# A change to a kernel

A Trainium2 kernel in raw Bass for eight cores. Each change is traced through the code before it is run; then its result is given, and at the end why.

## The inputs

The reference program's inputs, by name, type and shape, before any split over the cores:

~~~text
L0_attn_u: float32 [2, 1024, 128]
L0_attn_in_proj_w: float32 [776, 128]
L0_attn_conv1d_w: float32 [512, 1, 7]
L0_attn_conv1d_b: float32 [512]
L0_attn_dt_bias: float32 [4]
L0_attn_A_log: float32 [4]
L0_attn_D_w: float32 [4, 256]
L0_attn_D_b: float32 [4]
L0_attn_rms_w: float32 [256]
L0_attn_outproj_w: float32 [128, 256]
L0_ffn_ln1_w: float32 [4, 128]
L0_ffn_ln2_w: float32 [4, 128]
L0_ffn_wq: float32 [4, 128, 1024]
L0_ffn_wk: float32 [4, 128, 256]
L0_ffn_wv: float32 [4, 128, 256]
L0_ffn_wo: float32 [4, 1024, 128]
L0_ffn_wr: float32 [4, 128, 8]
L0_ffn_wg: float32 [4, 8, 128, 256]
L0_ffn_wu: float32 [4, 8, 128, 256]
L0_ffn_wd: float32 [4, 8, 256, 128]
~~~

## The kernel

This version passes the check below. Parts that the changes do not touch are left out, as marked.

~~~python
from contextlib import ExitStack
import numpy as np
import concourse.bass as bass
from concourse import mybir
F32 = mybir.dt.float32
F32R = mybir.dt.float32r
BF16 = mybir.dt.bfloat16
U32 = mybir.dt.uint32
ALU = mybir.AluOpType
ACT = mybir.ActivationFunctionType
AX = mybir.AxisListType
CORES = 8
P = 128
BATCH, SEQ, DM = 2, 1024, 128
SHARE = CORES // BATCH
OWN = SEQ // SHARE
OT = OWN // P
NT = SEQ // P
CW = 512
NCH = SEQ // CW
CT = CW // P
SH, SP, SN = 4, 64, 64
DI = SH * SP
TAPS = 7
PAD = TAPS // 2
CONV_ORDER = [0, 3, 1, 2]
CONV_PE = [3, 2]
RMS_EPS = 1e-5
NCHUNK = NT
NV = 2 * NCHUNK
LAYERS, NH, NKV, HD, FF, NE = 4, 16, 4, 64, 256, 8
LAST = LAYERS - 1
REP = NH // NKV
QW = REP * HD
WQKV = QW + P
WLAY = 2 + NE + NKV * HD
THETA, EPS = 10000.0, 1e-5
CLIP = 100.0
ROT = HD // 2
R_PROB, R_STAGE = 4, 3
LAG_RECIP, LAG_T, LAG_SPREAD, LAG_PV, LAG_O, LAG_DOWN = 1, 3, 3, 5, 6, 2
QUADS = [
# ... lines 43 to 46 left out
QUADS_LAST = [(0, 0), (1, 0), (0, 1), (1, 1), (2, 0), (2, 1), (3, 1), (3, 0)]
FIRST_HALVES = 2
OWN_QUERIES = {3: (0, 1), 4: (0,), 5: (1,)}
QUERY_SLOTS = 3
BLOCKS = list(dict.fromkeys((g, qt // CT) for g, qt in QUADS))
QKV_GROUPS = [(l, g) for l in range(LAST) for g, _ in BLOCKS] + [(LAST, g) for g in range(NKV)]
START = 71
GAP_LAST, GAP_HALVES, GAP_MOE = 12, 13, 16
POSITIONS = {
    ("qk_split", 0): -65, ("qk_split", 1): -40, ("norm", 0, 0): -14, ("tr", 0, 0): -12,
    ("qk", 0, 0, 0): (-11, 2, 3, 4), ("qk", 0, 2, 0): (-9, 2, 3, 4),
    ("qk", 0, 1, 0): (-6, 2, 3, 4), ("qk_split", 2): -5,
    ("qk", 1, 1, 0): (-4, 2, 4, 5), ("qk", 1, 2, 0): (-2, 2, 3, 4), ("v", 0): 0, ("qk_split", 3): 1,
    ("v", 1): 1, ("norm", 0, 1): 6, ("qk", 2, 0, 0): (6, 5, 8, 9), ("tr", 0, 1): 10,
    ("qk", 2, 1, 0): (15, 2, 8, 9), ("qk", 2, 2, 0): (17, 1, 7, 10), ("qk_split", 4): 22,
    ("wo", 0, 0): 23, ("qk", 3, 1, 0): (29, 2, 10, 11),
    ("qk", 3, 2, 0): (34, 2, 8, 9), ("qk_split", 5): 38, ("wo", 1, 0): 38,
    ("qk", 0, 0, 1): (41, 1, 8, 9), ("v", 2): 43, ("qk", 0, 1, 1): (46, 2, 8, 9),
    ("qk", 0, 2, 1): (48, 3, 11, 12), ("v", 3): 51, ("wo", 2, 0): 55, ("qk_split", 6): 57,
    ("qk", 1, 1, 1): (63, 2, 4, 5), ("qk", 1, 2, 1): (66, 2, 4, 5),
    ("qk", 2, 0, 1): (69, 3, 4, 6), ("wo", 3, 0): 71, ("norm", 1, 0): 74, ("qk_split", 7): 75,
    ("tr", 1, 0): 76, ("qk", 2, 1, 1): (78, 1, 4, 5), ("rt", 0): 81, ("qk", 2, 2, 1): (82, 1, 5, 6),
    ("wo", 0, 1): 86, ("qk", 3, 2, 1): (98, 1, 5, 6),
    ("qk", 3, 1, 1): (99, 1, 4, 5), ("wo", 1, 1): 103, ("gu_split", 0): 108, ("wo", 2, 1): 122,
    ("gu_split", 1): 123, ("wo", 3, 1): 135, ("norm", 1, 1): 136, ("tr", 1, 1): 139, ("rt", 1): 141,
}
POSITIONS_LAST = {
    ("qk_split", 0): -62, ("qk_split", 1): -60, ("norm", 0, 0): -25, ("tr", 0, 0): -22,
    ("qk", 0, 0, 0): (-21, 1, 5, 8), ("selh", 0): -14,
    ("qk", 0, 4, 0): (-12, 2, 4, 5), ("v", 0): -11, ("v", 1): -10, ("selx", 0): -9, ("norm", 0, 1): -8,
    ("qk", 1, 4, 0): (-8, 2, 5, 7), ("tr", 0, 1): -6, ("selh", 1): -4, ("qk", 0, 5, 0): (-3, 2, 4, 5),
    ("v", 2): -2, ("qk", 0, 0, 1): (0, 2, 5, 6), ("qk_split", 2): 3, ("selx", 1): 3,
    ("qk", 1, 5, 0): (7, 1, 4, 6), ("qk_split", 3): 8, ("v", 3): 11,
    ("qk", 2, 0, 0): (19, 2, 5, 6), ("qk", 2, 3, 0): (21, 2, 5, 6),
    ("qk", 2, 0, 1): (26, 2, 4, 5), ("qk", 3, 3, 0): (28, 1, 3, 4), ("gu_split", 0): 30,
    ("wo", 1, 0): 34, ("wo", 0, 0): 36, ("gu_split", 1): 37, ("wo", 2, 0): 47,
    ("wo", 3, 0): 49, ("norm", 1, 0): 50, ("tr", 1, 0): 54, ("rt", 0): 58,
}
POSITIONS_FIRST = {
    ("qk_split", 0): -57, ("norm", 0, 0): -30, ("x1", 1): -26, ("tr", 0, 0): -20,
    ("qk", 0, 0, 0): (-13, 2, 5, 6), ("qk_split", 1): -13, ("qk", 0, 2, 0): (-10, 1, 2, 6),
    ("qk", 0, 1, 0): (-9, 3, 4, 5), ("v", 1): -8, ("qk", 1, 1, 0): (-1, 3, 5, 6), ("qk_split", 2): 0,
    ("v", 0): 3, ("qk", 1, 2, 0): (5, 2, 3, 6), ("x1", 0): 6,
    ("qk", 2, 0, 0): (7, 1, 7, 9), ("qk", 2, 1, 0): (15, 1, 7, 8), ("qk", 2, 2, 0): (18, 3, 6, 9),
    ("qk_split", 3): 19, ("qk_split", 4): 20,
}
def make_schedule():
    slots, lags, first = [], {}, []
    def put(main=None):
        slots.append({"main": main, "side": None, "norm": None, "qk_split": None, "gu_split": None})
    for _ in range(START):
        put()
    for l in range(LAYERS):
        if l == LAST:
            for _ in range(GAP_LAST):
                put()
        first.append(len(slots))
        for n, (g, qt) in enumerate(QUADS_LAST if l == LAST else QUADS):
            if l == LAST and n == FIRST_HALVES:
                for _ in range(GAP_HALVES):
                    put()
            nk = (qt + 1) * CT if l == LAST else qt + 1
            for p in range(REP // 2):
                for hh in range(2):
                    put(("unit", l, g, qt, p, hh, nk))
        if l == LAST:
            for _ in range(GAP_MOE):
                put()
        experts = [(c, e) for c in range(1 if l == LAST else NCH) for e in range(NE)]
        for n, (c, e) in enumerate(experts):
            for fh in range(2):
                put(("gu", l, c, e, fh))
                if fh == 0 and 1 <= n < len(experts) - 1:
                    slots[-1]["gu_split"] = l * NCH * NE + n + 1
    for _ in range(10):
        put()
    def stand(k, field, what):
        assert slots[k][field] is None, (k, field, slots[k][field], what)
        slots[k][field] = what
    for l in range(LAYERS):
        own = {LAST: POSITIONS_LAST, 0: {**POSITIONS, **POSITIONS_FIRST}}
        for (kind, *rest), at in own.get(l, POSITIONS).items():
            at, *lag = at if isinstance(at, tuple) else (at,)
            k = first[l] + at
            if kind in ("qk_split", "gu_split"):
                stand(k, kind, l * len(BLOCKS) + rest[0] if kind == "qk_split" else l * NCH * NE + rest[0])
            elif kind == "norm":
                stand(k, "norm", (l, *rest))
            elif kind in ("x1", "selh", "selx"):
                stand(k, "side", (kind, *rest))
            else:
                ev = (kind, l, *rest)
                stand(k, "side", ev)
                if kind == "qk":
                    lags[ev] = lag
    return slots, lags
SLOTS, LAGS = make_schedule()
NS = len(SLOTS)
def numbered(what):
    found = [(k, what(s)) for k, s in enumerate(SLOTS) if what(s) is not None]
    return {thing: n for n, (_, thing) in enumerate(found)}, [k for k, _ in found]
def of_kind(field, kind):
    return lambda s: s[field] if s[field] and s[field][0] == kind else None
UNIT, UNIT_SLOT = numbered(of_kind("main", "unit"))
GU, GU_SLOT = numbered(of_kind("main", "gu"))
SIDE, SIDE_SLOT = numbered(lambda s: s["side"])
ITEM, ITEM_SLOT = numbered(of_kind("side", "qk"))
WO, WO_SLOT = numbered(of_kind("side", "wo"))
ROUTER, ROUTER_SLOT = numbered(of_kind("side", "rt"))
VALUES, _ = numbered(of_kind("side", "v"))
NORM, NORM_SLOT = numbered(lambda s: s["norm"])
GU_SPLIT, GU_SPLIT_SLOT = numbered(lambda s: s["gu_split"])
QK_SPLIT, QK_SPLIT_SLOT = numbered(lambda s: s["qk_split"])
UNITS, GUS, ITEMS = list(UNIT), list(GU), list(ITEM)
CHUNKS = [(n, part) for n, u in enumerate(UNITS) for part in range(2 if u[6] > CT else 1)]
CHUNK = {c: n for n, c in enumerate(CHUNKS)}
def last_chunk(n):
    return CHUNK.get((n, 1), CHUNK[n, 0])
def place_scores():
    used, places = [-1] * 4, []
    for n, u in enumerate(UNITS):
        sets = [(b,) for b in range(4)] if u[6] <= CT else [(0, 1), (2, 3)]
        banks = min(sets, key=lambda bs: (max(used[b] for b in bs), bs))
        places.append((banks[0], max(used[b] for b in banks)))
        for b in banks:
            used[b] = n
    return places
SCORES = place_scores()
def first_unit(l):
    return sum(u[1] < l for u in UNITS)
def first_gu(l):
    return sum(m[1] < l for m in GUS)
def out_of(n):
    _, l, g, qt, *_ = UNITS[n]
    return WO["wo", l, g, qt // CT if l < LAST else 0]
def tail(events, at, lag):
    return events[at - lag] if 0 <= at - lag < NS else None
def main_at(k, kind):
    m = SLOTS[k]["main"] if 0 <= k < NS else None
    return m if m and m[0] == kind else None
def side_at(k):
    return SLOTS[k]["side"] if 0 <= k < NS else None
def norm_at(k):
    return SLOTS[k]["norm"] if 0 <= k < NS else None
def items_at(k, stage):
    return [ev for ev in ITEMS if ITEM_SLOT[ITEM[ev]] + LAGS[ev][stage] == k]
def tiles_of(l, w, c):
    return OT if l == LAST and w == 1 else CT
def expert_width(l):
    return OWN if l == LAST else CW
def own_cols(what):
    halves = OWN_QUERIES[what]
    return slice(halves[0] * P, (halves[-1] + 1) * P)
def item_width(what):
    return 2 * P * len(OWN_QUERIES[what]) if what in OWN_QUERIES else CW
def query_slot(l, g, c):
    return g % 2 if l == LAST else (l * len(BLOCKS) + BLOCKS.index((g, c))) % QUERY_SLOTS
def qkv_of(ev):
    _, l, g, _, c = ev
    return l * len(BLOCKS) + (g if l == LAST else BLOCKS.index((g, c)))
def block_of(n):
    _, l, g, qt, *_ = UNITS[n]
    return ((l, g) if l == LAST else (l, BLOCKS.index((g, qt // CT)))), query_slot(l, g, qt // CT)
def scores_before(ev):
    _, l, g, what, c = ev
    if what == 0:
        done = [n for n, u in enumerate(UNITS) if u[1] < l and u[2] // 2 == g // 2]
    else:
        block = (l, g) if l == LAST else (l, BLOCKS.index((g, c)))
        done = [n for n in range(len(UNITS)) if block_of(n)[0] < block and block_of(n)[1] == query_slot(l, g, c)]
    return done[-1] + 1 if done else 0
def build(nc, u_tok, u_feat, w_in, conv_w, w_scan_out, rope, rope_own, mask_own, select_own, w_attn, w_o, w_layer,
          w_gate_up, w_down, out):
    with ExitStack() as ctx:
        def sb(name, shape, dt=F32):
            return ctx.enter_context(nc.sbuf_tensor(name, shape, dt))
        def sem(name):
            return ctx.enter_context(nc.semaphore(name))
# ... lines 225 to 242 left out
        wo = sb("wo", [P, 2, 2, DM])
# ... lines 244 to 247 left out
        k_hi = sb("k_hi", [P, NKV, SEQ], F32R)
        k_lo = sb("k_lo", [P, NKV, SEQ], F32R)
# ... lines 250 to 263 left out
        R_ROW = 32
# ... lines 265 to 269 left out
        top = sb("top", [P, NT, 8])
# ... lines 271 to 276 left out
        ARENA = 23040
# ... lines 278 to 298 left out
        ra = cut(2, CW)
        rb = cut(2, CW)
        SCAN_END = at[0]
# ... lines 302 to 306 left out
        SEQP = SEQ + 2 * PAD
# ... lines 308 to 357 left out
        ps_s = ctx.enter_context(nc.psum_tensor("ps_s", [P, 2, 2 * CW], F32))
        ps_t = ctx.enter_context(nc.psum_tensor("ps_t", [P, 2, CW], F32))
        ps_o = ctx.enter_context(nc.psum_tensor("ps_o", [P, 2, CW], F32))
        def bank(i):
            if i < 4:
                return ps_s[:, i // 2, (i % 2) * CW:(i % 2 + 1) * CW]
            return (ps_t if i < 6 else ps_o)[:, i % 2, :]
        side_bank = bank(7)
        def head_rows(j):
            return ps_o[:, 0, j % 2 * 2 * P:(j % 2 + 1) * 2 * P].rearrange("p (a n) -> p a n", a=2)
        ps_scores = ps_s[:, :, :].rearrange("p a b -> p (a b)")
        def score_pieces(n):
            nk = UNITS[n][6]
            return [(0, 2), (2, 5)] if nk == CT + 1 else [(k0, min(k0 + CT, nk)) for k0 in range(0, nk, CT)]
        def scores_of(n, lo, hi):
            at = SCORES[n][0] * CW + (2 * P if UNITS[n][6] == CT + 1 else 0)
            return ps_scores[:, at + lo:at + hi]
# ... lines 375 to 452 left out
        s_hi = sem("s_hi")
        s_lo = sem("s_lo")
# ... lines 455 to 478 left out
        def scan_unit(v):
            c, d = v // 2, v % 2
            return c, d, c if d == 0 else NT - 1 - c
        def c_cols(t, d):
            return c_pad[d * SN:(d + 1) * SN, t * P + 2 * d:t * P + 2 * d + P]
        def tiles_done(p):
            return slice(CT - 1 - p, CT + 1 + p, 2 * p + 1)
# ... lines 486 to 488 left out
        def heads(v):
            return v.rearrange("p (h e) -> p h e", h=SH)
        def item_of(buffer, ev):
            _, _, _, what, _ = ev
            place = buffer[:, ITEM[ev] % 2, 0:item_width(what)]
            return place.rearrange("p (a n) -> p a n", a=2) if what in OWN_QUERIES else place
        def item_table(ev, own, full):
            _, _, _, what, c = ev
            if what in OWN_QUERIES:
                return own[:, own_cols(what)].unsqueeze(1).to_broadcast([P, 2, item_width(what) // 2])
            return full[:, c * CW:(c + 1) * CW]
        def times_cosine(engine, ev):
            return engine.tensor_tensor(item_of(ra, ev), item_of(q_sb, ev), item_table(ev, cos_own, cos_t), ALU.mult)
        def times_sine(engine, ev):
            return engine.tensor_tensor(item_of(rb, ev), item_of(rb, ev), item_table(ev, sin_own, sin_t), ALU.mult)
        def high_parts(ev):
            _, l, g, what, c = ev
            b = query_slot(l, g, c)
            top, bottom = slice(0, HD), slice(HD, P)
            if what == 0:
                return [(k_hi[to, g + e, c * CW:(c + 1) * CW], lambda v, own=own: v[own])
                        for e, own in enumerate((top, bottom)) for to in (top, bottom)]
            if what not in OWN_QUERIES:
                return [(qs[rows, b, 2 * (what - 1) + h, :], lambda v, rows=rows: v[rows])
                        for h, rows in enumerate((top, bottom))]
            return [(qs[rows, b, 2 * pair + h, own_cols(what)], lambda v, rows=rows, pair=pair: v[rows, pair, :])
                    for h, rows in enumerate((top, bottom)) for pair in range(2)]
        def stream(l, w):
            return x_own if (l, w) == (LAST, 1) else x
        def clips_before(l, w, c):
            return NORM[l, w, c] - NCH
        N_RV = 13
        N_VAR = NT
        @block.sync
        def _(sp):
# ... lines 524 to 535 left out
            for n, part in enumerate(mask_parts):
                sp.dma_start(part, mask_own[:, n * OWN:(n + 1) * OWN]).then_inc(s_own, 16)
            def load_qkv(i):
                l, g = QKV_GROUPS[i]
                sp.dma_start(wqkv[:, i % 2, :], w_attn[l * NKV + g]).then_inc(s_wqkv[i % 2], 16)
            def load_wo(n):
                _, l, g, _ = list(WO)[n]
                sp.dma_start(wo[:, n % 2, :, :], w_o[l * NKV + g]).then_inc(s_wo[n % 2], 16)
            def load_layer(l):
                sp.dma_start(wlay[:, l % 2, :], w_layer[l]).then_inc(s_wl[l % 2], 16)
            def load_expert(j):
                sp.dma_start(w_stage[:, j % R_STAGE, :], w_gate_up[j // (NCH * NE) * NE + j % NE])\
                    .then_inc(s_we[j % R_STAGE], 16)
            def load_down(l):
                sp.dma_start(wd[:, :, :], w_down[l]).then_inc(s_wd, 16)
# ... lines 551 to 557 left out
            for k in range(NS):
                ev = side_at(k - 1)
                if ev and ev[0] == "qk":
                    i, w = ITEM[ev], item_width(ev[3])
                    sp.wait_ge(s_sf, SIDE[ev] + 1)
                    for n in range(P // ROT):
                        to, fr = slice(n * ROT, (n + 1) * ROT), slice((n ^ 1) * ROT, ((n ^ 1) + 1) * ROT)
                        sp.dma_start(rb[to, i % 2, 0:w], q_sb[fr, i % 2, 0:w]).then_inc(s_swap[i % 2], 16)
                i = SLOTS[k]["qk_split"]
                if i is not None and i + 2 < len(QKV_GROUPS):
# ... lines 568 to 591 left out
            def fill(ap, value):
                steps[0] += 1
                pool.memset(ap, value).then_inc(s_cstep, 1)
            def keep(ap, pattern, base, ch, fill_value):
                pool.affine_select(out=ap, in_=ap, compare_op=ALU.is_ge, fill=fill_value, base=base,
                                   pattern=pattern, channel_multiplier=ch).then_inc(s_const, 1)
# ... lines 598 to 624 left out
            def root(n, tiles=slice(0, NT)):
                pool.wait_ge(s_var, n + 1)
                pool.tensor_tensor(rstd[:, tiles], var[:, tiles], neg_half[:, tiles], ALU.pow).then_inc(s_pow, 1)
# ... lines 628 to 658 left out
            def add_expert(m):
                _, l, c, e, _ = GUS[m]
                yi, dst, tiles = m // 2, stream(l, 1), slice(c * CT, c * CT + tiles_of(l, 1, c))
                pool.wait_ge(s_yw, yi + 1)
                if e:
                    pool.wait_ge(s_ya, yi)
                else:
                    pool.wait_ge(s_clip, clips_before(l, 1, c) + 1)
                pool.tensor_tensor(dst[:, tiles, :], dst[:, tiles, :], y_sb[:, yi % 2, 0:tiles_of(l, 1, c), :], ALU.add)\
                    .then_inc(s_ya, 1)
# ... lines 669 to 677 left out
        def _(act):
# ... lines 679 to 690 left out
            act.activation(dt_l[:, :, :], dt_u[:, :, :], ACT.Ln).then_inc(s_dtl, 1)
            def silu(part):
                j, col, n = part
                cols = slice(col, col + n)
                if part in conv_pe:
                    i = conv_pe.index(part)
                    act.wait_ge(s_cpe, i + 1)
                    dst = c_pad[:, 1 + col:1 + col + n] if j == 3 else xbT[:, j, cols]
                    ins = act.activation(dst, bank(4 + i)[:, 0:n], ACT.Silu, bias=cb[:, j:j + 1])
                else:
                    act.wait_ge(s_conv, conv_dve.index(part) + 1)
                    ins = act.activation(xbT[:, j, cols], xbT[:, j, cols], ACT.Silu)
                ins.then_inc(s_silu, 1)
# ... lines 704 to 729 left out
            def skip(t):
                for h in range(SH):
                    ins = act.activation(y[:, t, h * SP:(h + 1) * SP], xb[:, t, h * SP:(h + 1) * SP], ACT.Copy,
                                         scale=d_t[:, t, h:h + 1])
                ins.then_inc(s_yi, 1)
            def tile_squares(p):
                act.wait_ge(s_yr, NT + 2 * p + 2)
                for t in range(NT)[tiles_done(p)]:
                    ins = act.activation(squares[:, t, :], y[:, t, :], ACT.Square, accum_out=ssq[:, t:t + 1])
                ins.then_inc(s_ssq, 1)
# ... lines 740 to 762 left out
            def side_out(ev):
# ... lines 764 to 776 left out
                if kind == "selh":
                    cols = slice(ev[1] * P, (ev[1] + 1) * P)
                    act.activation(own_T[:, cols], side_bank[:, 0:P], ACT.Copy, scale=wlay[:, LAST % 2, 0:1])\
                        .then_inc(s_oh, 1)
                    act.activation(own_hi[:, cols], side_bank[:, 0:P], ACT.Copy, scale=wlay[:, LAST % 2, 0:1])\
                        .then_inc(s_sf, 1)
                if kind in ("x1", "selx"):
# ... lines 784 to 786 left out
                if kind == "v":
                    act.activation(v_all[:, 2 * ev[2]:2 * ev[2] + 2, :],
                                   side_bank.rearrange("p (t n) -> p t n", t=2), ACT.Copy).then_inc(s_sf, 1)
                if kind == "qk":
                    n = ITEM[ev]
                    if n >= 2:
                        act.wait_ge(s_rs, n - 1)
                    w = item_width(ev[3])
                    act.activation(q_sb[:, n % 2, 0:w], side_bank[:, 0:w], ACT.Copy).then_inc(s_sf, 1)
            def high(ev):
                act.wait_ge(s_rs, ITEM[ev] + 1)
                if scores_before(ev):
                    act.wait_ge(s_s, scores_before(ev))
                for out_piece, piece in high_parts(ev):
                    ins = act.activation(out_piece, piece(item_of(ra, ev)), ACT.Copy)
                ins.then_inc(s_hi, 1)
            def transposed_out(n):
                quad, p, hh, nk = n // 4 % 2, UNITS[n][4], UNITS[n][5], UNITS[n][6]
                for part in range(2 if nk > CT else 1):
                    ch = CHUNK[n, part]
                    k0, k1 = part * CT, min(nk, part * CT + CT)
                    act.wait_ge(s_t, ch + 1)
                    if n // 4 >= 2:
                        act.wait_ge(s_pv, n // 4 - 1)
                    act.activation(prob_t[:, quad, p, hh, k0:k1, :],
                                   ps_t[:, ch % 2, 0:(k1 - k0) * P].rearrange("p (k n) -> p k n", n=P),
                                   ACT.Copy).then_inc(s_ev, 1)
            def spread_out(j):
                act.wait_ge(s_rt, j + 1)
                if j >= 2:
                    act.wait_ge(s_oe, j - 1)
                act.activation(r_out[:, j % 2, :, :], head_rows(j), ACT.Copy).then_inc(s_rw, 1)
            def exponentials(n):
                l, w = UNITS[n][1], UNITS[n][6] * P
                act.wait_ge(s_m, n + 1)
                if n >= R_PROB:
                    act.wait_ge(s_t, last_chunk(n - R_PROB) + 1)
                if l > 0 and n == first_unit(l) + 1:
                    act.wait_ge(s_dn, first_gu(l) // 2 - 1)
                if l > 0 and n == first_unit(l) + 2:
                    act.wait_ge(s_dn, first_gu(l) // 2)
                if l > 0 and n == first_unit(l) + 3:
                    act.wait_ge(s_ya, first_gu(l) // 2)
                act.activation(prob[:, n % R_PROB, 0:w], scores_of(n, 0, w), ACT.Exp,
                               bias=negmax[:, n % R_ROW:n % R_ROW + 1],
                               accum_out=rowsum[:, n % R_ROW:n % R_ROW + 1]).then_inc(s_e, 1)
            def gate(m):
                _, l, c, e, fh = GUS[m]
                n = expert_width(l)
                act.wait_ge(s_gu, m + 1)
                if m >= 2:
                    act.wait_ge(s_a, m - 1)
                if m < first_gu(l) + 2:
                    act.wait_ge(s_t, last_chunk(first_unit(l + 1) - R_PROB) + 1)
                act.activation(sg[:, m % 2, 0:n], bank(m % 2 * 2)[:, 0:n], ACT.Silu).then_inc(s_sg, 1)
# ... lines 842 to 854 left out
            def router_exp(ev):
                _, l, c = ev
                tiles = slice(c * CT, c * CT + tiles_of(l, 1, c))
                act.wait_ge(s_rv, ROUTER[ev] * N_RV + 1)
                act.activation(pe_[:, tiles, :], pe_[:, tiles, :], ACT.Exp).then_inc(s_re, 1)
            def qk_high(i):
                act.wait_ge(s_wqkv[i % 2], 16 * (i // 2 + 1))
                done = [ev for ev in ITEMS if qkv_of(ev) == i - 2]
                if done:
                    act.wait_ge(s_side, SIDE[done[-1]] + 1)
                ins = act.activation(wqk_hi[:, i % 2, 0:QW], wqkv[:, i % 2, 0:QW], ACT.Copy)
                if QKV_GROUPS[i][1] % 2 == 0:
                    ins = act.activation(wqk_hi[:, i % 2, QW:], wqkv[:, i % 2, QW:], ACT.Copy, scale=HD ** -0.5)
                ins.then_inc(s_qhi, 1)
            def expert_high(j):
                act.wait_ge(s_we[j % R_STAGE], 16 * (j // R_STAGE + 1))
                if j >= 2:
                    act.wait_ge(s_gu, 2 * (j - 1))
                act.activation(wg_hi[:, j % 2, :], w_stage[:, j % R_STAGE, :], ACT.Copy).then_inc(s_ghi, 1)
            act.wait_ge(s_own, 80)
            for n, part in enumerate(mask_parts):
                ins = act.activation(mask_b[:, n * OWN:(n + 1) * OWN], part, ACT.Copy)
            ins.then_inc(s_mask, 1)
            for k in range(NS):
                if side_at(k - 1):
                    side_out(side_at(k - 1))
                if SLOTS[k]["gu_split"] is not None:
                    expert_high(SLOTS[k]["gu_split"])
                if SLOTS[k]["qk_split"] is not None:
                    qk_high(SLOTS[k]["qk_split"])
                if main_at(k, "gu"):
                    gate(GU[main_at(k, "gu")])
                u = main_at(k - LAG_T, "unit")
                if u:
                    transposed_out(UNIT[u])
                for ev in items_at(k, 1):
                    high(ev)
                if main_at(k, "unit"):
                    exponentials(UNIT[main_at(k, "unit")])
                u = main_at(k - LAG_SPREAD, "unit")
                if u and UNIT[u] % 4 == 3:
                    spread_out(UNIT[u] // 4)
                if side_at(k - 2) and side_at(k - 2)[0] == "rt":
                    router_exp(side_at(k - 2))
                m = main_at(k - LAG_DOWN, "gu")
                if m and m[4] == 1:
                    weigh_expert(GU[m])
        @block.vector
        def _(dve):
            vs = [0]
            def step(ins):
                vs[0] += 1
                ins.then_inc(s_vs, 1)
                dve.wait_ge(s_vs, vs[0])
# ... lines 909 to 930 left out
            dve.scalar_tensor_tensor(out=dt_u[:, :, :], in0=dtr[:, :, :], scalar=-1.0, in1=dtr[:, :, :],
                                     op0=ALU.mult, op1=ALU.max).then_inc(s_mag, 1)
            dve.wait_ge(s_dte, 1)
            dve.tensor_scalar(dt_u[:, :, :], dt_e[:, :, :], 1.0, None, ALU.add).then_inc(s_one, 1)
# ... lines 935 to 955 left out
            dve.scalar_tensor_tensor(out=cum2[:, :, :], in0=flat_sums[0], scalar=-1.0, in1=flat_sums[1],
                                     op0=ALU.mult, op1=ALU.subtract).then_inc(s_cum2, 1)
            dve.tensor_tensor(exp_w[:, :, :], bank(7)[:, 2 * P:2 * P + NV * SH].rearrange("p (v h) -> p v h", h=SH),
                              ncum[:, :, :], ALU.add).then_inc(s_wexp, 1)
            dve.wait_ge(s_rhi, 1)
            dve.tensor_tensor(cum_rows[NV * SH:P, :], bank(7)[NV * SH:P, 3 * P:4 * P],
                              cum_rows[NV * SH:P, :].bitcast(F32), ALU.subtract).then_inc(s_rlo, 1)
            convolve(*conv_dve[4:6])
            dve.wait_ge(s_dd, 1)
# ... lines 965 to 969 left out
            def own_products(v):
                return bank(4 + v % 2).rearrange("p (a q e) -> p a q e", a=2, q=4)[:, :, 0:4:3, :]
            def by_pairs(ap):
                return ap.rearrange("p (a b e) -> p a b e", a=2, b=2)
# ... lines 974 to 997 left out
            def tile_variances(p):
                dve.wait_ge(s_ssq, p + 1)
                dve.tensor_scalar(var[:, tiles_done(p)], ssq[:, tiles_done(p)], 1.0 / DI, RMS_EPS, ALU.mult, ALU.add)\
                    .then_inc(s_var, 1)
            def gated(p):
                dve.wait_ge(s_pow, p + 1)
                dve.wait_ge(s_zs, NT // 2)
                for t in range(NT)[tiles_done(p)]:
                    ins = dve.scalar_tensor_tensor(out=y[:, t, :], in0=y[:, t, :], scalar=rstd[:, t:t + 1],
                                                   in1=gates[:, t, :], op0=ALU.mult, op1=ALU.mult)
                ins.then_inc(s_un, 1)
# ... lines 1009 to 1025 left out
            def moments(src, tiles):
                for t in range(NT)[tiles]:
                    step(dve.bn_stats(bn[:, t % 2, :], src[:, t, :]))
                    step(dve.bn_aggr(mean_var[:, t, :], bn[:, t % 2, :]))
                dve.tensor_scalar(var[:, tiles], mean_var[:, tiles, 1], EPS, None, ALU.add).then_inc(s_var, 1)
            def normalise(src, t):
                return dve.tensor_scalar(src[:, t, :], src[:, t, :], mean_var[:, t, 0:1], rstd[:, t:t + 1],
                                         ALU.subtract, ALU.mult)
# ... lines 1034 to 1048 left out
            def clip(src, tiles):
                clips[0] += 1
                dve.tensor_scalar(src[:, tiles, :], src[:, tiles, :], -CLIP, CLIP, ALU.max, ALU.min)\
                    .then_inc(s_clip, 1)
                dve.wait_ge(s_clip, clips[0])
            def norm_squares(l, w, c):
                src, n, q = stream(l, w), tiles_of(l, w, c), NORM[l, w, c]
                tiles = slice(c * CT, c * CT + n)
                if w:
                    dve.wait_ge(s_sf, SIDE["wo", l, NKV - 1, c] + 1)
                elif l:
                    dve.wait_ge(s_ya, GU["gu", l - 1, c, NE - 1, 1] // 2 + 1)
# ... lines 1061 to 1072 left out
            def norm_scale(l, w, c):
                src, n, q = stream(l, w), tiles_of(l, w, c), NORM[l, w, c]
                tiles = slice(c * CT, c * CT + n)
                dve.wait_ge(s_pow, N_VAR + q + 1)
                dve.tensor_tensor(hn[:, 0:n, :], src[:, tiles, :],
                                  rstd[:, tiles].unsqueeze(2).to_broadcast([P, n, DM]), ALU.mult).then_inc(s_hn, 1)
            def side_add(ev):
                _, l, g, c = ev
                dst, n = stream(l, 1), tiles_of(l, 1, c)
                dve.wait_ge(s_side, SIDE[ev] + 1)
                tiles = slice(c * CT, c * CT + n)
                dve.tensor_tensor(dst[:, tiles, :], side_bank[:, 0:n * P].rearrange("p (t d) -> p t d", t=n),
                                  dst[:, tiles, :], ALU.add).then_inc(s_sf, 1)
            def norm_low(ev):
                kind, i = ev[0], SIDE[ev]
                dve.wait_ge(s_sf, i + 1)
                if kind == "tr":
                    _, l, w, c = ev
                    cols = slice(c * CW, c * CW + tiles_of(l, w, c) * P)
                    dve.tensor_tensor(h_lo[:, cols], hT[:, cols], h_hi[:, cols].bitcast(F32), ALU.subtract)\
                        .then_inc(s_hl, 1)
                else:
                    cols = slice(ev[1] * P, (ev[1] + 1) * P)
                    dve.tensor_tensor(own_lo[:, cols], own_T[:, cols], own_hi[:, cols].bitcast(F32), ALU.subtract)\
                        .then_inc(s_ol, 1)
            def multiply(ev):
                i = ITEM[ev]
                dve.wait_ge(s_sf, SIDE[ev] + 1)
                if i >= 2:
                    dve.wait_ge(s_lo, i - 1)
                times_cosine(dve, ev).then_inc(s_rc, 1)
            def rotate(ev):
                i = ITEM[ev]
                dve.wait_ge(s_swap[i % 2], 64 * (i // 2 + 1))
                times_sine(dve, ev).then_inc(s_rp, 1)
                dve.wait_ge(s_rc, i + 1)
                dve.wait_ge(s_rp, i + 1)
                dve.tensor_tensor(item_of(ra, ev), item_of(ra, ev), item_of(rb, ev), ALU.add).then_inc(s_rs, 1)
            def low(ev):
                _, l, g, what, c = ev
                cols, b = slice(c * CW, (c + 1) * CW), query_slot(l, g, c)
                dve.wait_ge(s_hi, ITEM[ev] + 1)
                if what == 0:
                    for e in range(2):
                        own = slice(e * HD, (e + 1) * HD)
                        for to in (slice(0, HD), slice(HD, P)):
                            ins = dve.tensor_tensor(k_lo[to, g + e, cols], item_of(ra, ev)[own],
                                                    k_hi[own, g + e, cols].bitcast(F32), ALU.subtract)
                else:
                    for p in range(2) if what in OWN_QUERIES else (what - 1,):
                        src = item_of(ra, ev)[:, p, :] if what in OWN_QUERIES else item_of(ra, ev)
                        dst = own_cols(what) if what in OWN_QUERIES else slice(0, CW)
                        for h in range(2):
                            own, other = slice(h * HD, (h + 1) * HD), slice((1 - h) * HD, (2 - h) * HD)
                            ins = dve.tensor_tensor(qs[other, b, 2 * p + h, dst], src[own],
                                                    qs[own, b, 2 * p + h, dst].bitcast(F32), ALU.subtract)
                ins.then_inc(s_lo, 1)
            def maximum(n):
                dve.wait_ge(s_s, n + 1)
                dve.tensor_reduce(negmax[:, n % R_ROW:n % R_ROW + 1], scores_of(n, 0, UNITS[n][6] * P), AX.X, ALU.max,
                                  negate=True).then_inc(s_m, 1)
            def row_recips(j):
                dve.wait_ge(s_e, 4 * j + 4)
                col = 4 * j % R_ROW
                if j >= 1:
                    dve.wait_ge(s_rt, j)
                dve.reciprocal(rrow[:, 0:4], rowsum[:, col:col + 4]).then_inc(s_r, 1)
                dve.wait_ge(s_r, j + 1)
                dve.tensor_copy(r_wide[:, :].rearrange("p (h d) -> p h d", d=HD),
                                rrow[:, 0:4].unsqueeze(2).to_broadcast([P, 4, HD])).then_inc(s_w, 1)
            def quad_out(n):
                j = n // 4
                ring, col = out_of(n) % 2, UNITS[n][3] % CT * P
                dve.wait_ge(s_rw, j + 1)
                dve.wait_ge(s_pv, j + 1)
                if out_of(n) >= 2:
                    dve.wait_ge(s_side, SIDE[list(WO)[out_of(n) - 2]] + 1)
                dve.tensor_tensor(o_t[:, ring, :, col:col + P],
                                  head_rows(j), r_out[:, j % 2, :, :], ALU.mult).then_inc(s_oe, 1)
            def half(m):
                _, l, c, e, fh = GUS[m]
                n, yi = expert_width(l), m // 2
                dve.wait_ge(s_sg, m + 1)
                if yi >= 2:
                    dve.wait_ge(s_dn, yi - 1)
                if m < first_gu(l) + 4:
                    dve.wait_ge(s_t, last_chunk(first_unit(l + 1) - R_PROB + 1 + yi % 2) + 1)
                dve.tensor_tensor(a_t[:, yi % 2, fh, 0:n], sg[:, m % 2, 0:n], bank(m % 2 * 2 + 1)[:, 0:n], ALU.mult)\
                    .then_inc(s_a, 1)
            def router_first(ev):
                _, l, c = ev
                n = tiles_of(l, 1, c)
                tiles, i = slice(c * CT, c * CT + n), ROUTER[ev]
                logits = side_bank[:, 0:n * NE].rearrange("p (t e) -> p t e", e=NE)
                dve.wait_ge(s_side, SIDE[ev] + 1)
                dve.tensor_reduce(r1[:, tiles], logits, AX.X, ALU.max).then_inc(s_rmax, 1)
                dve.wait_ge(s_rmax, i + 1)
                dve.tensor_tensor(pe_[:, tiles, :], logits, r1[:, tiles].unsqueeze(2).to_broadcast([P, n, NE]),
                                  ALU.subtract).then_inc(s_rv, 1)
                dve.wait_ge(s_rv, i * N_RV + 1)
                dve.sem_inc(s_sf, 1)
# ... lines 1174 to 1178 left out
                def rstep(ins, alone=False):
                    rv[0] += 1
                    ins.then_inc(s_rv, 1)
                    dve.wait_ge(s_rv, i * N_RV + rv[0])
                    if alone:
                        dve.sem_inc(s_alone, 1)
                def wide(ap, m):
                    return ap.unsqueeze(2).to_broadcast([P, n, m])
# ... lines 1187 to 1210 left out
            def qk_low(i):
                dve.wait_ge(s_qhi, i + 1)
                ins = dve.tensor_tensor(wqk_lo[:, i % 2, 0:QW], wqkv[:, i % 2, 0:QW],
                                        wqk_hi[:, i % 2, 0:QW].bitcast(F32), ALU.subtract)
                if QKV_GROUPS[i][1] % 2 == 0:
                    ins = dve.scalar_tensor_tensor(out=wqk_lo[:, i % 2, QW:], in0=wqkv[:, i % 2, QW:], scalar=HD ** -0.5,
                                                   in1=wqk_hi[:, i % 2, QW:].bitcast(F32), op0=ALU.mult, op1=ALU.subtract)
                ins.then_inc(s_qlo, 1)
            def expert_low(j):
                dve.wait_ge(s_ghi, j + 1)
                dve.tensor_tensor(wg_lo[:, j % 2, :], w_stage[:, j % R_STAGE, :], wg_hi[:, j % 2, :].bitcast(F32),
                                  ALU.subtract).then_inc(s_glo, 1)
            for k in range(NS):
                u = main_at(k - LAG_O, "unit")
# ... lines 1225 to 1228 left out
                ev = side_at(k - 1)
                if ev and ev[0] == "wo":
                    side_add(ev)
                if ev and ev[0] == "rt":
                    router_first(ev)
                if main_at(k, "unit"):
                    maximum(UNIT[main_at(k, "unit")])
                if norm_at(k):
                    norm_squares(*norm_at(k))
                ev = side_at(k - 2)
                if ev and ev[0] in ("tr", "selh"):
                    norm_low(ev)
                for ev in items_at(k, 2):
                    low(ev)
                u = main_at(k - LAG_RECIP, "unit")
                if u and UNIT[u] % 4 == 3:
                    row_recips(UNIT[u] // 4)
                ev = side_at(k - 3)
                if ev and ev[0] == "rt":
                    router_rest(ev)
                for ev in items_at(k, 0):
                    multiply(ev)
                for ev in items_at(k + 1, 1):
                    rotate(ev)
                if main_at(k, "gu"):
                    half(GU[main_at(k, "gu")])
                if SLOTS[k]["gu_split"] is not None:
                    expert_low(SLOTS[k]["gu_split"])
                if SLOTS[k]["qk_split"] is not None:
                    qk_low(SLOTS[k]["qk_split"])
            dve.wait_ge(s_ya, len(GUS) // 2)
            clip(x_own, slice(0, OT))
            step(dve.tensor_tensor(x_own[:, :, :], x_own[:, :, :], x1_own[:, :, :], ALU.add))
            moments(x_own, slice(0, OT))
            dve.wait_ge(s_pow, N_VAR + len(NORM) + 1)
            for t in range(OT):
                normalise(x_own, t).then_inc(s_fin, 1)
        @block.tensor
        def _(pe):
# ... lines 1268 to 1289 left out
            def convolve(i):
                j, col, n = conv_pe[i]
                for k in range(TAPS):
                    ins = pe.matmul(bank(4 + i)[:, 0:n], diag[j][:, k, :], proj[:, j, col + k:col + k + n],
                                    start=(k == 0), stop=(k == TAPS - 1))
                ins.then_inc(s_cpe, 1)
# ... lines 1296 to 1320 left out
            ins.then_inc(s_dd, 1)
            pe.wait_ge(s_silu, len(conv_dve) + len(conv_pe))
            pe.wait_ge(s_zs, NT // 2)
            pe.wait_ge(s_rlo, 1)
# ... lines 1325 to 1334 left out
            def decays(v):
                c, d, t = scan_unit(v)
                rows = slice(d * SN, (d + 1) * SN)
                if v >= 2:
                    pe.wait_ge(s_dec, v - 1)
                    pe.wait_ge(s_mix, v - 1)
                pe.matmul(bank(v % 2), unit_rows[:, v:v + 1].to_broadcast([P, P]),
                          cum_heads.rearrange("p h t -> p (h t)"), start=True, stop=False)
                pe.matmul(bank(v % 2), ident_b[:, :], order_b[:, d, :].unsqueeze(1).to_broadcast([P, SH, P]),
                          start=False, stop=True)
                pe.matmul(bank(2 + v % 2)[:, 0:P], xbT[rows, 2, t * P:(t + 1) * P], c_cols(t, d),
                          start=True, stop=True).then_inc(s_eg, 1)
# ... lines 1347 to 1372 left out
            def transpose_gated(p):
                pe.wait_ge(s_un, p + 1)
                if p >= 2:
                    pe.wait_ge(s_une, p - 1)
                for k, t in enumerate(range(NT)[tiles_done(p)]):
                    for j in range(2):
                        ins = pe.transpose(bank(unt_banks[p])[:, (k * 2 + j) * P:(k * 2 + j + 1) * P],
                                           y[:, t, j * P:(j + 1) * P], ident[:, :])
                ins.then_inc(s_unt, 1)
# ... lines 1382 to 1393 left out
            def split_product(dst, w_hi, w_lo, hi, lo):
                pe.matmul(dst, w_hi, hi, start=True, stop=False)
                pe.matmul(dst, w_hi, lo, start=False, stop=False)
                return pe.matmul(dst, w_lo, hi, start=False, stop=True)
            def fill_side(ev):
# ... lines 1399 to 1422 left out
                if kind == "qk":
# ... lines 1424 to 1426 left out
                    if what in OWN_QUERIES:
                        cols, n = own_cols(what), item_width(what) // 2
                        pe.wait_ge(s_ol, cols.stop // P)
                        for p in range(2):
                            ins = split_product(side_bank[:, p * n:(p + 1) * n], wqk_hi[:, b, p * P:(p + 1) * P],
# ... lines 1432 to 1438 left out
                if kind == "wo":
                    _, l, g, c = ev
                    n = WO[ev]
                    pe.wait_ge(s_wo[n % 2], 16 * (n // 2 + 1))
                    pe.wait_ge(s_oe, max(m for m in range(len(UNITS)) if out_of(m) == n) // 4 + 1)
                    for t in range(tiles_of(l, 1, c)):
                        for p in range(2):
                            ins = pe.matmul(side_bank[:, t * P:(t + 1) * P], o_t[:, n % 2, p, t * P:(t + 1) * P],
                                            wo[:, n % 2, p, :], start=(p == 0), stop=(p == 1))
                if kind == "rt":
                    _, l, c = ev
                    pe.wait_ge(s_hh, NORM[l, 1, c] + 1)
                    for t in range(tiles_of(l, 1, c)):
                        col = (c * CT + t) * P
                        ins = pe.matmul(side_bank[:, t * NE:(t + 1) * NE], hT[:, col:col + P],
                                        wlay[:, l % 2, 2:2 + NE], start=True, stop=True)
                ins.then_inc(s_side, 1)
            def scores(n):
                _, l, g, qt, p, hh, nk = UNITS[n]
                c = qt // CT if l < LAST else 0
                if l < LAST:
                    need = [ITEM["qk", l, g // 2 * 2, 0, c], ITEM["qk", l, g, 1 + p, c]]
                else:
                    need = [ITEM["qk", l, g // 2 * 2, 0, qt]] + [
                        ITEM["qk", l, g, what, 0] for what, halves in OWN_QUERIES.items()
                        if qt in halves and ("qk", l, g, what, 0) in ITEM]
                assert all(ITEM_SLOT[i] + LAGS[ITEMS[i]][2] < UNIT_SLOT[n] for i in need), (UNITS[n], need)
                pe.wait_ge(s_lo, max(need) + 1)
                before = SCORES[n][1]
                if before >= 0:
                    pe.wait_ge(s_e, before + 1)
                if l > 0 and before < first_unit(l):
                    pe.wait_ge(s_a, first_gu(l) - (SCORES[n][0] < 2 and nk <= CT))
                if l == LAST:
                    pe.wait_ge(s_mask, 1)
                q = qs[:, query_slot(l, g, c), 2 * p + hh, qt % CT * P:(qt % CT + 1) * P]
                for k0, k1 in score_pieces(n):
                    w = max(k1 - k0, 2) * P
                    dst = scores_of(n, k0 * P, k0 * P + w)
                    pe.matmul(dst, q, k_hi[:, g, k0 * P:k0 * P + w], start=True, stop=False)
                    last = k1 == nk
                    ins = pe.matmul(dst, q, k_lo[:, g, k0 * P:k0 * P + w], start=False, stop=not last)
                    if last:
                        cols, mask = ((k0 * P, k0 * P + w), mask_b)
# ... lines 1483 to 1499 left out
            def spread(j):
                pe.wait_ge(s_w, j + 1)
                if j >= 1:
                    pe.wait_ge(s_oe, j)
                for p in range(2):
                    ins = pe.transpose(head_rows(j)[:, p, :], r_wide[:, p * P:(p + 1) * P],
                                       ident[:, :])
                ins.then_inc(s_rt, 1)
# ... lines 1508 to 1568 left out
def layouts(a, core):
# ... lines 1570 to 1581 left out
    def rows(v):
        return np.broadcast_to(v[None], (P, v.size))
    small = np.concatenate([cw, cb, rms, rows(a["L0_attn_dt_bias"]), rows(a["L0_attn_dt_bias"]),
                            rows(a["L0_attn_A_log"]), rows(a["L0_attn_A_log"]), rows(a["L0_attn_D_b"]),
                            np.tile(np.eye(SH, dtype=np.float32), (P // SH, 1)),
                            np.tile(np.repeat(np.eye(NV, dtype=np.float32), SH, axis=0), (2, 1))], axis=1)
# ... lines 1588 to 1595 left out
    own = np.concatenate([ch * CW + places for ch in range(NCH)])
# ... lines 1597 to 1613 left out
def kernel(**inputs):
    import concourse.bacc as bacc
    from concourse.bass_utils import run_bass_kernel_spmd
    a = {k: np.asarray(v) for k, v in inputs.items()}
    maps = [{n: np.ascontiguousarray(v) for n, v in layouts(a, core).items()} for core in range(CORES)]
    nc = bacc.Bacc("TRN2", target_bir_lowering=False, num_devices=CORES)
    aps = {n: nc.dram_tensor(n, v.shape, F32, kind="ExternalInput").ap() for n, v in maps[0].items()}
    out = nc.dram_tensor("out", (P, OT, DM), F32, kind="ExternalOutput").ap()
    build(nc, out=out, **aps)
    r = run_bass_kernel_spmd(nc, maps, core_ids=list(range(CORES)))
    each = np.stack([r.results[core]["out"] for core in range(CORES)]).reshape(BATCH, SHARE, P, OT, DM)
    return each.transpose(0, 3, 2, 1, 4).reshape(BATCH, SEQ, DM)
~~~

## The check

Each version is built for the chip and then run in the instruction-level simulator with its race detector on. The run must end, and the outputs must be finite and agree with the reference within bounds. A version can fail by a data race, a semaphore race, a deadlock, NaN or inf, wrong values, a read of memory that it has not written, or a refusal by the build. The simulator fills memory that was never written with NaN and refuses most reads of bytes that still belong to an earlier tile.

## Change 1, to the kernel above

~~~diff
--- before.py
+++ after.py
@@ -138,7 +138,7 @@
                 ev = (kind, l, *rest)
                 stand(k, "side", ev)
                 if kind == "qk":
-                    lags[ev] = lag
+                    lags[ev] = lag + [lag[1] + 2, lag[2] + 2] if ev[3] == 0 and len(lag) == 3 else lag
     return slots, lags
 SLOTS, LAGS = make_schedule()
 NS = len(SLOTS)
@@ -190,6 +190,14 @@
     return SLOTS[k]["norm"] if 0 <= k < NS else None
 def items_at(k, stage):
     return [ev for ev in ITEMS if ITEM_SLOT[ITEM[ev]] + LAGS[ev][stage] == k]
+def parts_of(ev):
+    return range(2 if ev[3] == 0 else 1)
+def parts_at(k, stage):
+    return [(ev, e) for ev in ITEMS for e in parts_of(ev) if ITEM_SLOT[ITEM[ev]] + LAGS[ev][stage + 2 * e] == k]
+HIGH = {part: n for n, part in enumerate(part for k in range(NS) for part in parts_at(k, 1))}
+LOW = {part: n for n, part in enumerate(part for k in range(NS) for part in parts_at(k, 2))}
+def lows_of(ev):
+    return max(LOW[ev, e] for e in parts_of(ev)) + 1
 def tiles_of(l, w, c):
     return OT if l == LAST and w == 1 else CT
 def expert_width(l):
@@ -501,13 +509,12 @@
             return engine.tensor_tensor(item_of(ra, ev), item_of(q_sb, ev), item_table(ev, cos_own, cos_t), ALU.mult)
         def times_sine(engine, ev):
             return engine.tensor_tensor(item_of(rb, ev), item_of(rb, ev), item_table(ev, sin_own, sin_t), ALU.mult)
-        def high_parts(ev):
+        def high_parts(ev, e):
             _, l, g, what, c = ev
             b = query_slot(l, g, c)
             top, bottom = slice(0, HD), slice(HD, P)
             if what == 0:
-                return [(k_hi[to, g + e, c * CW:(c + 1) * CW], lambda v, own=own: v[own])
-                        for e, own in enumerate((top, bottom)) for to in (top, bottom)]
+                return [(k_hi[to, g + e, c * CW:(c + 1) * CW], lambda v: v[(top, bottom)[e]]) for to in (top, bottom)]
             if what not in OWN_QUERIES:
                 return [(qs[rows, b, 2 * (what - 1) + h, :], lambda v, rows=rows: v[rows])
                         for h, rows in enumerate((top, bottom))]
@@ -793,11 +800,11 @@
                         act.wait_ge(s_rs, n - 1)
                     w = item_width(ev[3])
                     act.activation(q_sb[:, n % 2, 0:w], side_bank[:, 0:w], ACT.Copy).then_inc(s_sf, 1)
-            def high(ev):
+            def high(ev, e):
                 act.wait_ge(s_rs, ITEM[ev] + 1)
                 if scores_before(ev):
                     act.wait_ge(s_s, scores_before(ev))
-                for out_piece, piece in high_parts(ev):
+                for out_piece, piece in high_parts(ev, e):
                     ins = act.activation(out_piece, piece(item_of(ra, ev)), ACT.Copy)
                 ins.then_inc(s_hi, 1)
             def transposed_out(n):
@@ -887,8 +894,8 @@
                 u = main_at(k - LAG_T, "unit")
                 if u:
                     transposed_out(UNIT[u])
-                for ev in items_at(k, 1):
-                    high(ev)
+                for part in parts_at(k, 1):
+                    high(*part)
                 if main_at(k, "unit"):
                     exponentials(UNIT[main_at(k, "unit")])
                 u = main_at(k - LAG_SPREAD, "unit")
@@ -1099,7 +1106,7 @@
                 i = ITEM[ev]
                 dve.wait_ge(s_sf, SIDE[ev] + 1)
                 if i >= 2:
-                    dve.wait_ge(s_lo, i - 1)
+                    dve.wait_ge(s_lo, lows_of(ITEMS[i - 2]))
                 times_cosine(dve, ev).then_inc(s_rc, 1)
             def rotate(ev):
                 i = ITEM[ev]
@@ -1108,16 +1115,15 @@
                 dve.wait_ge(s_rc, i + 1)
                 dve.wait_ge(s_rp, i + 1)
                 dve.tensor_tensor(item_of(ra, ev), item_of(ra, ev), item_of(rb, ev), ALU.add).then_inc(s_rs, 1)
-            def low(ev):
+            def low(ev, e):
                 _, l, g, what, c = ev
                 cols, b = slice(c * CW, (c + 1) * CW), query_slot(l, g, c)
-                dve.wait_ge(s_hi, ITEM[ev] + 1)
+                dve.wait_ge(s_hi, HIGH[ev, e] + 1)
                 if what == 0:
-                    for e in range(2):
-                        own = slice(e * HD, (e + 1) * HD)
-                        for to in (slice(0, HD), slice(HD, P)):
-                            ins = dve.tensor_tensor(k_lo[to, g + e, cols], item_of(ra, ev)[own],
-                                                    k_hi[own, g + e, cols].bitcast(F32), ALU.subtract)
+                    own = slice(e * HD, (e + 1) * HD)
+                    for to in (slice(0, HD), slice(HD, P)):
+                        ins = dve.tensor_tensor(k_lo[to, g + e, cols], item_of(ra, ev)[own],
+                                                k_hi[own, g + e, cols].bitcast(F32), ALU.subtract)
                 else:
                     for p in range(2) if what in OWN_QUERIES else (what - 1,):
                         src = item_of(ra, ev)[:, p, :] if what in OWN_QUERIES else item_of(ra, ev)
@@ -1238,8 +1244,8 @@
                 ev = side_at(k - 2)
                 if ev and ev[0] in ("tr", "selh"):
                     norm_low(ev)
-                for ev in items_at(k, 2):
-                    low(ev)
+                for part in parts_at(k, 2):
+                    low(*part)
                 u = main_at(k - LAG_RECIP, "unit")
                 if u and UNIT[u] % 4 == 3:
                     row_recips(UNIT[u] // 4)
@@ -1457,13 +1463,13 @@
                 _, l, g, qt, p, hh, nk = UNITS[n]
                 c = qt // CT if l < LAST else 0
                 if l < LAST:
-                    need = [ITEM["qk", l, g // 2 * 2, 0, c], ITEM["qk", l, g, 1 + p, c]]
+                    need = [(("qk", l, g // 2 * 2, 0, c), g % 2), (("qk", l, g, 1 + p, c), 0)]
                 else:
-                    need = [ITEM["qk", l, g // 2 * 2, 0, qt]] + [
-                        ITEM["qk", l, g, what, 0] for what, halves in OWN_QUERIES.items()
+                    need = [(("qk", l, g // 2 * 2, 0, qt), g % 2)] + [
+                        (("qk", l, g, what, 0), 0) for what, halves in OWN_QUERIES.items()
                         if qt in halves and ("qk", l, g, what, 0) in ITEM]
-                assert all(ITEM_SLOT[i] + LAGS[ITEMS[i]][2] < UNIT_SLOT[n] for i in need), (UNITS[n], need)
-                pe.wait_ge(s_lo, max(need) + 1)
+                assert all(ITEM_SLOT[ITEM[ev]] + LAGS[ev][2 + 2 * e] < UNIT_SLOT[n] for ev, e in need), (UNITS[n], need)
+                pe.wait_ge(s_lo, max(LOW[part] for part in need) + 1)
                 before = SCORES[n][1]
                 if before >= 0:
                     pe.wait_ge(s_e, before + 1)
~~~

### Trace

1. Hunks in order.
   - `make_schedule`: key items (`ev[3] == 0`) get lags extended from three to five: `lag[1] + 2` and `lag[2] + 2` are appended.
   - `parts_of`, `parts_at`, `HIGH`, `LOW`, `lows_of`: new numbering of half-items by slot.
   - `high_parts` and `high`: the four copies into `k_hi` become two per half `e`; `s_hi` is incremented per half.
   - ACT loop: `parts_at(k, 1)` replaces `items_at(k, 1)`.
   - `multiply`: the wait on `s_lo` becomes `lows_of(ITEMS[i - 2])`; it guards `ra`.
   - `low`: one half of `k_lo` per call; it waits `s_hi` by `HIGH` and increments `s_lo` per half.
   - DVE loop: `parts_at(k, 2)`.
   - `scores`: `need` names halves; the assertion takes each half's low lag, and the `s_lo` wait follows `LOW`.

2. Lag indexing. For layer 0, `("qk", 0, 0, 0): (-13, 2, 5, 6)` from `POSITIONS_FIRST` gives `at = -13` and `lag = [2, 5, 6]`. The event is `("qk", 0, 0, 0, 0)`, with `ev[3] = 0`, so the lags become `[2, 5, 6, 7, 8]`. `parts_at(k, stage)` reads `stage + 2 * e`: highs at indices 1 and 3, lows at 2 and 4. Query items have one part and three lags, so no index overruns. `items_at(k, 0)` and `items_at(k + 1, 1)` still drive multiply and rotate from indices 0 and 1.

3. Do `HIGH` and `LOW` match issue order? ACT walks `for k in range(NS)` and calls `high` in `parts_at(k, 1)` order; `HIGH` enumerates the same way. DVE and `LOW` likewise. Layer 0 with `first[0] = START = 71`:
   - key item: highs at slots 63 and 65, lows at 64 and 66;
   - `("qk", 0, 2, 0): (-10, 1, 2, 6)`: high at 63, low at 67;
   - `("qk", 0, 1, 0): (-9, 3, 4, 5)`: high at 66, low at 67.

   `HIGH` is 0 for key half 0, 1 for the query at slot 63, 2 for key half 1. `LOW` is 0 and 1 for the key halves. The counts agree with the increments, because every call increments once. The numbering is sound.

4. The `low` body. Half `e` reads `item_of(ra, ev)[own]` and `k_hi[own, g + e, cols]`, and `high_parts(ev, e)` has written `k_hi[to, g + e, ...]` for both `to`, including `to == own`. The wait `s_hi >= HIGH[ev, e] + 1` covers exactly those copies. Operand partitions are the ones used before the split: both inputs start on `own`. No read of unwritten bytes appears here.

5. Does the build's assertion in `scores` hold for odd heads? Odd `g` now needs the second low.
   - Middle layers: second lows at -5 and 17 for chunk 0, 52 and 77 for chunk 1. The first query lows of groups 1 and 3 are at 1 and 40 for chunk 0, and 68 and 104 for chunk 1, all later than the key lows. Their own assertions already force the units beyond them.
   - Layer 0: the second lows of chunk 0 stand at -5 and 18; group 1's first query low is at -1 + 5 = 4, and group 3's is at 40.
   - Last layer: second lows at -11, 8, 27 and 33. Group 1 starts at 4 (qt 0) and 25 (qt 1); group 3 starts at 37.

   The assertion does not fire, so the build proceeds past it.

6. Is the `multiply` wait reachable? DVE issues `low` and `multiply` from one in-order stream; within a slot `low(*part)` stands before `multiply(ev)`. The wait is `dve.wait_ge(s_lo, lows_of(ITEMS[i - 2]))`, and `s_lo` is incremented only by `low` on DVE. So both lows of item `i - 2` must stand at or before the slot of `multiply(i)`.

7. Run layer 0 by hand. Items sorted by slot: item 0 is the key item at 58, item 1 is `(0, 2, 0)` at 61, item 2 is `(0, 1, 0)` at 62. No other "qk" position lies between.
   - Slot 60: `multiply(0)`.
   - Slot 62: `multiply(1)`, lag 1, and `rotate` of items 0 and 1 (both highs stand at 63).
   - Slot 64: `low(item 0, 0)`; `s_lo` becomes 1.
   - Slot 65: `multiply(2)`, since 62 + 3 = 65. Here `i = 2`, so `lows_of(ITEMS[0]) = max(0, 1) + 1 = 2`.
   - Slot 66: `low(item 0, 1)`, since 58 + 8 = 66.

   DVE stands at slot 65 waiting for `s_lo >= 2` with `s_lo` at 1. The only next increment is its own instruction in slot 66, behind the wait. Before the change the only low was at 64, and the wait was for `i - 1 = 1`, which was met.

8. Can anything else release it? Item 1's low is at slot 67, on the same stream and also behind the wait. ACT completes key half 1 in slot 65, which raises `s_hi` only. ACT then reaches slot 66, where `high` of item 2 waits `s_rs >= 3`, but `rotate` of item 2 stands behind the DVE wait as well. PE's first unit waits on `s_lo`. All queues come to rest.

9. Other places with the same shape.
   - Layers 0 to 2, chunk 1: `("qk", 0, 0, 1): (41, 1, 8, 9)` has its second low at 52, while `("qk", 0, 2, 1): (48, 3, 11, 12)`, two items on, multiplies at 51. This is a second stall of the same kind.
   - Middle layers, chunk 0: -4 against -5, and 18 against 17; these pass.
   - Middle layers, key item at 69: the multiply of the item at 82 is at 83 against 77; this passes.
   - Last layer: -6 against -11, 21 against 8, and 29 for the item after 26, which looks at a query item. The multiply at 28 looks back to the item at 19, whose second low is at 27. These pass.

10. Races on `ra`: the stronger wait only orders more, and the second high precedes the second low by `s_hi`, so `ra` is not overwritten early. The left-out parts of `scores` and `side_out` cannot add an increment to `s_lo` ahead of DVE unless an unseen line does so; the printed increments are all in `low`.

11. Weighing: one fault is certain on every schedule and is met in slot 65, before the first attention unit. DVE waits for a count that its own later instruction must supply. The forecast is a deadlock.

Verdict before the run: it deadlocks (chance of passing: 3 in 100).

### Result

The version deadlocked.

~~~text
DeadlockException: Deadlock detected!
simulate(): machine quiescent with 39 timeline(s) still parked — deadlock:
  core 0 I-10755: parked on SemWait { wait: SyncWait { sync_type: semaphore, id: 185, ant_name: Some("s_lo"), wait_mode: sem_ge_imm, wait_value: Some(4), wait_reg: None }, receive_overhead_ns: 29 }
  core 0 I-1220: parked on SemWait { wait: SyncWait { sync_type: semaphore, id: 183, ant_name: Some("s_rs"), wait_mode: sem_ge_imm, wait_value: Some(3), wait_reg: None }, receive_overhead_ns: 8 }
~~~

## Trying a fix

Steps 7 and 9 found it. The likely owner of `s_lo` at 4 is PE's first unit (LOW 3, plus 1); `s_rs` at 3 is ACT's `high` of item 2. Both sit behind `multiply(2)`. Other parked timelines are not shown. The offset 2 is one slot too long.

~~~diff
--- before.py
+++ after.py
@@ -139,5 +139,5 @@
                 stand(k, "side", ev)
                 if kind == "qk":
-                    lags[ev] = lag + [lag[1] + 2, lag[2] + 2] if ev[3] == 0 and len(lag) == 3 else lag
+                    lags[ev] = lag + [lag[1] + 1, lag[2] + 1] if ev[3] == 0 and len(lag) == 3 else lag
     return slots, lags
 SLOTS, LAGS = make_schedule()
~~~

In layer 0 the second low moves to slot 65, and for chunk 1 to offset 51. Each then shares its slot with the dependent `multiply`, and DVE issues `low` first. The other key items already had room. `HIGH` and `LOW` recount themselves, and every second high still precedes its low by a slot. What remains is a left-out line that reads `s_hi` or `s_lo` by the old count, which the deadlock would have hidden. That risk looks small. Chance of passing: 88 in 100.

The patched version passed the check.

The run confirms the new offsets; the patched version was not run on a chip. It cures the fault: both halves' lows now stand ahead of the waits that count them. It halves the two-slot spacing for all key items, even those that had room. No run tested chunk 1 alone. "By a slot" is false for some lags: `(69, 3, 4, 6)` gives two, `(-21, 1, 5, 8)` three.

## Why change 1 failed

An engine's wait on a count that only its own instructions raise is met only if the last increment counted stands earlier in its stream. Before the change each item had one `low`, and the increments that `multiply` waits for on `s_lo` all stood ahead of that wait.

One engine's stream runs in order: the Trainium skill, PSUM — Partial Sum Buffer, calls VectorE's queue strict FIFO. A chip would hang too (not run); the Trainium skill, Debugging Trainium Hangs, lists unsatisfiable semaphore waits as a cause.

The trace in hindsight. The forecast was right, and by the real cause. Steps 6 and 7 decided it, and step 8 named the ACT wait that the message shows, and PE's wait on `s_lo`.

One number is false. Step 5 says "group 1's first query low is at -1 + 5 = 4"; the lags are (3, 5, 6), so the low is at -1 + 6 = 5, and 4 is the high. The assertion holds either way.

Step 9's second stall, multiply at 51 against the low at 52, is real by recount, but the failing run stopped before it. In the patched version that low stands at 51, ahead of the multiply in the same slot.

Step 10 rested on left-out lines for other increments of `s_lo`; the results agree with it.

To carry over. When one completion count is split into parts issued at later schedule slots, check, for every wait on that count by the engine that raises it, that the last part waited for is issued earlier in that engine's own stream, in each layer's position table.
